# A change to a kernel

A Trainium2 kernel in raw Bass. Each change is traced through the code before it is run; then its result is given, and at the end why.

## The inputs

From the reference program:

~~~python
kernel_name = 'mk_adaln_ffn_d2_seqx_r4_0ea196'
~~~

The reference program's inputs, by name, type and shape:

~~~text
x: float32 [8, 512, 256]
itok_B_0_8: int32 [8]
itok_B_0_7: int32 [8]
L0_cond_W1: float32 [10, 256, 64]
L0_cond_b1: float32 [10, 64]
L0_cond_W2: float32 [10, 64, 256]
L0_cond_b2: float32 [10, 256]
L0_cond_gamma: float32 [10, 256]
L0_cond_beta: float32 [10, 256]
L0_ffn_W1: float32 [1024, 256]
L0_ffn_b1: float32 [1024]
L0_ffn_W2: float32 [256, 1024]
L0_ffn_b2: float32 [256]
L1_cond_weight: float32 [8, 256, 256]
L1_cond_bias: float32 [8, 256]
L1_ffn_w1: float32 [1024, 256]
L1_ffn_conv_w: float32 [1024, 1, 3]
L1_ffn_conv_b: float32 [1024]
L1_ffn_w2: float32 [256, 1024]
~~~

## The kernel

This version passes the check below. Parts that the changes do not touch are left out, as marked.

~~~python
from contextlib import ExitStack
import numpy as np
import concourse.bass as bass
from concourse import mybir
ALU = mybir.AluOpType
ACT = mybir.ActivationFunctionType
AX_X = mybir.AxisListType.X
F32 = mybir.dt.float32
F16 = mybir.dt.float16
BF16 = mybir.dt.bfloat16
I32 = mybir.dt.int32
U16 = mybir.dt.uint16
P = 128
OFFSET = 1536.0
ROUND = float(3 << 22) + 0x6600
QMAX = 127.0
INTEGER = float(3 << 22)
UNIT = 2.0 ** -24
QEPS = 1e-5
LN_EPS = 1e-5
def build_program(nc, t):
    B, S, D = t["x"].shape
    H = t["w1a"].shape[1]
# ... lines 24 to 27 left out
    KH = H // P
    TB = S // P
# ... lines 30 to 33 left out
    assert TB == 4 and KD == 2 and KH == 8 and S == 512 and A == 64 and B % 2 == 0
    with ExitStack() as ctx:
        def sb(name, shape, dt=F32):
            return ctx.enter_context(nc.sbuf_tensor(name, shape, dt))
        def sem(name):
            return ctx.enter_context(nc.semaphore(name))
        def sems(name, n):
            return [sem(f"{name}{k}") for k in range(n)]
        def wait(eng, s, n):
            if isinstance(n, int) and n <= 0:
                return
            eng.wait_ge(s, n)
# ... lines 46 to 56 left out
        raw_all = sb("raw_all", [P, 4, KD * H])
        raw = [raw_all[:, n, :] for n in range(4)]
        tern = [sb(f"tern{n}", [P, KD * H], BF16) for n in range(4)]
        wsum = sb("wsum", [P, 4])
        tiny = sb("tiny", [P, 1])
        ws = sb("ws", [P, 4])
# ... lines 63 to 68 stand in the diff
        convb = sb("convb", [P, KH])
        w_up0 = tern[0][:, :].rearrange("p (k h) -> p k h", k=KD)
        w_dn0 = tern[1][:, :].rearrange("p (k d) -> p k d", k=KH)
        w_up1 = tern[2][:, :].rearrange("p (k h) -> p k h", k=KD)
        w_dn1 = tern[3][:, :].rearrange("p (k d) -> p k d", k=KH)
        x2T = sb("x2T", [P, TB, KD, P])
        xT = [sb("xT", [P, KD, S]), x2T[:, :, :, :].rearrange("p a k c -> p (a k c)").rearrange("p (k s) -> p k s", k=KD)]
# ... lines 76 to 83 left out
        dqb = [sb(f"dqb{k}", [P, S]) for k in range(2)]
        mid_all = [sb(f"mid{k}", [P, 2 * S + 1]) for k in range(2)]
        hT = sb("hT", [A + 1, S])
# ... lines 87 to 101 left out
        qc = sb("qc", [P, 2, 4, 32], BF16)
        qT = [sb(f"qT{k}", [P, 2, KD, P], BF16) for k in range(2)]
        qcT = [sb(f"qcT{k}", [P, 2, P], BF16) for k in range(2)]
# ... lines 105 to 113 stand in the diff
        r1 = [sb(f"r1_{k}", [P, H], F16) for k in range(TB)]
        q1T = [sb(f"q1T{k}", [P, KH, P], BF16) for k in range(TB)]
        b1row, b1rest = g1[1], g1[0]
        xs = sb("xs", [P, PAIRS, 2, D])
        lowb = mid_all[0][:, 0:H].bitcast(BF16)
        junk = mid_all[1][:, 0:H].bitcast(BF16)
# ... lines 120 to 132 left out
        PAIR = TB // 2
        s_const = sem("s_const")
        s_ident = sem("s_ident")
        s_ones = sem("s_ones")
        s_hone = sem("s_hone")
        s_raw = sems("s_raw", 4)
# ... lines 139 to 144 stand in the diff
        s_b1z = sem("s_b1z")
        s_ldb1 = sem("s_ldb1")
        s_ldid = sem("s_ldid")
# ... lines 148 to 165 left out
        s_nmean = sems("s_nmean", PAIR)
# ... lines 167 to 179 left out
        s_qT = sem("s_qT")
        s_zqT = sems("s_zqT", PAIR)
        s_xb = sem("s_xb")
# ... lines 183 to 189 stand in the diff
        s_q1T = sems("s_q1T", TB)
        s_dn = sem("s_dn")
        s_down = sem("s_down")
        s_x1 = sems("s_x1", PAIR)
# ... lines 194 to 197 left out
        def tokens(b):
            return xs[:, PAIR * b:PAIR * (b + 1), :, :].rearrange("p n a d -> p (n a) d")
# ... lines 200 to 204 left out
        SP2 = S + 2
        amy = sb("amy", [P, TB])
        sy = sb("sy", [P, TB])
        qsy = sb("qsy", [P, TB])
# ... lines 209 to 225 stand in the diff
        wideT = {k: q1T[k] for k in (2, 3)}
        def wide_bits(b, k):
            return b == B - 1 and k >= 2
        def silu_out(b, k):
# ... lines 230 to 235 stand in the diff
        dq2 = [sb(f"dq2_{k}", [P, 2]) for k in range(PAIR)]
        down2_out = sb("down2_out", [P, TB, D])
        mid = [mid_all[k][:, 1:2 * S + 1].rearrange("p (r s) -> p r s", r=2) for k in range(2)]
        BANK_D2 = 1
        KT = KH // 2
# ... lines 241 to 252 left out
        p_dq2 = sem("p_dq2")
# ... lines 254 to 268 left out
        p_mid = sem("p_mid")
        p_first = sem("p_first")
        p_sum = sem("p_sum")
        p_cT = sems("p_cT", TB)
        p_silu = sems("p_silu", TB)
        p_am2 = sem("p_am2")
        p_s2 = sem("p_s2")
        p_qs2 = sems("p_qs2", TB)
        p_r2 = sems("p_r2", TB)
# ... lines 278 to 280 left out
        p_part = sems("p_part", PAIR)
        p_q2T = sems("p_q2T", TB)
        p_dn = sems("p_dn", TB)
        p_o = sems("p_o", PAIR)
# ... lines 285 to 287 left out
        def on(op, b, *k):
            if 0 <= b < B:
                op(b, *k)
# ... lines 291 to 296 left out
        def tile(b, j):
            return TB * b + j + 1
        def pair(b, p):
            return PAIR * b + p + 1
# ... lines 301 to 315 left out
        def _(sp):
# ... lines 317 to 339 left out
            def transpose1(b, j):
                sp.wait_ge(s_r1[j], b + 1)
                wait(sp, s_dn, tile(b - 1, j))
                sp.dma_start_transpose(q1T[j][:, :, :].bitcast(U16), r1[j][:, :].bitcast(U16)).then_inc(s_q1T[j], 16)
# ... lines 344 to 356 left out
            def transpose2(b, k):
# ... lines 358 to 361 left out
                sp.dma_start_transpose(q2T[k][:, :, :], r2[k][:, :].bitcast(U16)).then_inc(p_q2T[k], 16)
            def transpose_y(b):
                sp.wait_ge(p_ry[0], b + 1)
                sp.wait_ge(p_ry[1], b + 1)
                wait(sp, p_up, KH * (b - 1))
# ... lines 367 to 426 left out
        def _(act):
# ... lines 428 to 441 left out
            def scaled_weights(n):
                act.wait_ge(s_wsc, 2 * n + 2)
# ... lines 444 to 455 left out
            def bias_leading():
                act.wait_ge(s_wsc, 2)
# ... lines 458 to 519 left out
            def dequant_down1(b, k):
                act.wait_ge(s_dn, tile(b, 2 + k))
                act.wait_ge(s_dq1, pair(b, 1))
                wait(act, s_x1[1], b)
                act.activation(down[:, k, :], bank(BANK_DN)[:, k * D:(k + 1) * D], ACT.Copy,
                               scale=dq1[1][:, k:k + 1]).then_inc(s_down, 1)
# ... lines 526 to 537 left out
            def lead_scales(b):
# ... lines 539 to 542 left out
                wait(act, p_a, KH * (b - 1))
# ... lines 544 to 552 left out
            def silu(b, k):
                act.wait_ge(p_cT[k], b + 1)
                if wide_bits(b, k):
                    act.wait_ge(p_cT[TB - 1], b)
                else:
                    if b == 0 and k < 2:
                        act.wait_ge(s_r1[k + 2], B)
                    wait(act, p_r2[(k + 2) % TB], b + 1 if k >= 2 else b)
                act.activation(silu_out(b, k), bank(bank_c(b, k), 2), ACT.Silu).then_inc(p_silu[k], 1)
            def round2(b, k):
                act.wait_ge(p_qs2[k], b + 1)
                if b == 0:
                    act.wait_ge(s_q1T[k], 16 * B)
                wait(act, p_q2T[k], 16 * b)
                act.activation(r2[k][:, :], silu_out(b, k), ACT.Copy, scale=qs2[k][:, 0:1]) \
                    .then_inc(p_r2[k], 1)
            def round_wide(k):
                act.wait_ge(p_qs2[k], B)
# ... lines 571 to 577 left out
            def dequant2(b, k):
                act.wait_ge(p_dn[k], b + 1)
                act.wait_ge(p_dq2, pair(b, k // 2))
                wait(act, p_o[k // 2], b)
                act.activation(down2_out[:, k, :], bank(BANK_D2)[:, (k % 2) * D:(k % 2 + 1) * D], ACT.Copy,
                               scale=dq2[k // 2][:, k % 2:k % 2 + 1]).then_inc(p_part[k // 2], 1)
# ... lines 584 to 642 left out
        def _(pool):
# ... lines 644 to 658 left out
            def bias_table():
                pool.wait_ge(s_ldid, 16)
                pool.tensor_tensor(subjects[:, :], id32[:, 32:32 + NS], id32[:, 64:64 + NS], ALU.add).then_inc(s_subj, 1)
                pool.wait_ge(s_subj, 1)
                pool.tensor_tensor(subjects[:, :], subjects[:, :], id32[:, 96:96 + NS], ALU.add).then_inc(s_subj, 1)
# ... lines 664 to 685 left out
            def residual(b, p):
                n = PAIR * b + p
                if b == 0:
                    pool.wait_ge(s_ldb2, 16)
                pool.wait_ge(s_xx, pair(b, p))
                pool.tensor_tensor(xs[:, n, :, :], xs[:, n, :, :],
                                   b2f[:, :].unsqueeze(1).to_broadcast([P, 2, D]), ALU.add).then_inc(s_xb, 1)
# ... lines 693 to 708 left out
            def scale_of_up1(b, p):
                if b == 0:
                    pool.wait_ge(s_wsc, 1)
                pool.wait_ge(s_sz, pair(b, p))
                wait(pool, s_gelu, tile(b - 1, 2 * p + 1))
                pool.tensor_scalar(dqz[p][:, :], sz[p][:, :], ws[:, 0:1], 0.0, ALU.mult, ALU.add).then_inc(s_dqz, 1)
# ... lines 715 to 731 stand in the diff
                pool.wait_ge(s_down, 2 * b + 2)
                pool.wait_ge(s_xb, pair(b, 1))
                pool.tensor_tensor(xs[:, n, :, :], xs[:, n, :, :], down[:, :, :], ALU.add).then_inc(s_x1[1], 1)
            def spread_of_up(b):
                wait(pool, p_bc, b)
                pool.wait_ge(p_sy, b + 1)
# ... lines 738 to 745 stand in the diff
                if b == 0:
# ... lines 747 to 773 stand in the diff
                pool.tensor_scalar(wide[k][:, HH:H], silu_out(B - 1, k)[:, HH:H], qs2[k][:, 0:1], ROUND, ALU.mult, ALU.add) \
                    .then_inc(p_wide[1], 1)
            def add2(b, p):
                pool.wait_ge(p_part[p], 2 * b + 2)
                n = PAIR * b + p
                pool.tensor_tensor(xs[:, n, :, :], xs[:, n, :, :], down2_out[:, 2 * p:2 * p + 2, :], ALU.add) \
                    .then_inc(p_o[p], 1)
# ... lines 781 to 787 stand in the diff
                on(middle_tap, s, 0)
                on(middle_tap, s, 1)
                on(add2, s - 3, 1)
                on(tap_sum, s, 0)
                on(scale_of_down, s - 2, 1)
                on(middle_tap, s, 2)
                on(middle_tap, s, 3)
                on(middle_tap, s, 4)
                on(spread_of_up, s + 1)
                on(tap_sum, s, 1)
                on(middle_tap, s, 5)
                on(middle_tap, s, 6)
            def first():
                negative_mean(0, 0); residual(0, 0); negative_mean(0, 1); residual(0, 1)
                inverse_deviation(0, 0); inverse_deviation(0, 1); bias_rest(); split_scales(0, 0); negative_mean(1, 0)
                scale_of_up1(0, 0); residual(1, 0); inverse_deviation(1, 0); negative_mean(1, 1); split_scales(0, 1)
                residual(1, 1); clipped_weights(1); inverse_deviation(1, 1); scale_of_up1(0, 1); negative_mean(2, 0)
                residual(2, 0); split_scales(1, 0); round1(0, 0); inverse_deviation(2, 0); negative_mean(2, 1)
                residual(2, 1); scale_of_up1(1, 0); round1(0, 1); split_scales(1, 1); inverse_deviation(2, 1)
                round1(0, 2); negative_mean(3, 0); scale_of_down1(0, 0); round1(0, 3)
                scale_of_down1(0, 1); split_scales(2, 0); scale_of_up1(1, 1); inverse_deviation(3, 0); residual(3, 0)
                round1(1, 0); scale_of_up1(2, 0); clipped_weights(2); negative_mean(3, 1); split_scales(2, 1)
                round1(1, 1); negative_mean(4, 0); clipped_weights(3); round1(1, 2); inverse_deviation(3, 1)
                scale_of_up1(2, 1); round1(1, 3); scale_of_down1(1, 0); split_scales(3, 0); scale_of_down1(1, 1)
                inverse_deviation(4, 0); round1(2, 0); scale_of_up1(3, 0); negative_mean(4, 1); round1(2, 1)
                split_scales(3, 1); add_down1(0); bias_table(); inverse_deviation(4, 1); negative_mean(5, 0)
                round1(2, 2); scale_of_down1(2, 0); scale_of_up1(3, 1); negative_mean(5, 1); scale_of_down1(2, 1)
                round1(2, 3); inverse_deviation(5, 0); residual(3, 1); round1(3, 0); split_scales(4, 0); round1(3, 1)
                add_down1(1); inverse_deviation(5, 1); scale_of_up1(4, 0); scale_of_down1(3, 0); negative_mean(6, 0)
                round1(3, 2); split_scales(4, 1); scale_of_up1(4, 1); round1(3, 3); add_down1(2); negative_mean(6, 1)
                inverse_deviation(6, 0); split_scales(5, 0); round1(4, 0); scale_of_up1(5, 0); split_scales(5, 1)
                inverse_deviation(6, 1); negative_mean(7, 0); scale_of_down1(3, 1); round1(4, 1); round1(4, 2)
                residual(4, 0); scale_of_up1(5, 1); scale_of_down1(4, 0); negative_mean(7, 1); round1(4, 3)
                split_scales(6, 0); add_down1(3); inverse_deviation(7, 0); round1(5, 0); inverse_deviation(7, 1)
                residual(4, 1); scale_of_down1(4, 1); scale_of_up1(6, 0); round1(5, 1); split_scales(6, 1)
                round1(5, 2); scale_of_up1(6, 1); scale_of_down1(5, 0); residual(5, 0); round1(5, 3)
                split_scales(7, 0); round1(6, 0); scale_of_down1(5, 1); split_scales(7, 1); scale_of_up1(7, 0)
                add_down1(4); round1(6, 1); spread_of_up(0); round1(6, 2); residual(5, 1); scale_of_up1(7, 1)
                scale_of_down1(6, 0); round1(6, 3); residual(6, 0); round1(7, 0); middle_tap(0, 0)
# ... lines 827 to 836 stand in the diff
                round2(7, 0); round2(7, 1); add2(6, 0); scale_of_down(7, 0); round_wide(2); scale_of_down(7, 1)
                add2(6, 1); round_wide(3)
            run(first, slot2, ending)
# ... lines 840 to 845 stand in the diff
                dve.tensor_scalar(chosen[:, :], langs[:, :], row_of[:, 0:1], None, ALU.is_equal).then_inc(s_chosen, 1)
            def weight_scale(n):
                dve.wait_ge(s_wtot, n + 1)
                dve.tensor_scalar(ws[:, n:n + 1], psum[:, BANK_TOTAL[n], n:n + 1], 1.0 / NW, QEPS, ALU.mult, ALU.max) \
                    .then_inc(s_wsc, 1)
                dve.wait_ge(s_wsc, 2 * n + 1)
# ... lines 852 to 857 stand in the diff
                dve.tensor_scalar(lowb, raw[n], nthr[:, n:n + 1], None, ALU.is_lt).then_inc(s_low, 1)
                dve.wait_ge(s_low, n + 1)
# ... lines 860 to 864 left out
            def add_adapted(b, p):
                dve.wait_ge(s_admm, pair(b, p))
                if b == 0:
                    dve.wait_ge(s_ldx0[p], 16)
                else:
                    dve.wait_ge(s_ldx[b % 2], 16 * ((b + 1) // 2))
                wait(dve, s_zg, pair(b - 1, p))
                wait(dve, s_ssq, pair(b - 1, p))
                for k in range(2):
                    ins = dve.scalar_tensor_tensor(out=xx[p][:, k, :],
                                                   in0=bank(bank_adapted(b, p))[:, k * D:(k + 1) * D],
                                                   scalar=1.0, in1=xs[:, PAIR * b + p, k, :], op0=ALU.mult,
                                                   op1=ALU.add, accum_out=sums[p][:, k:k + 1])
                ins.then_inc(s_xx, 1)
            def centre(b, p):
                dve.wait_ge(s_nmean[p], b + 1)
                dve.wait_ge(s_gb, b + 1)
                wait(dve, s_z, pair(b, p - 1))
                for k in range(2):
                    ins = dve.scalar_tensor_tensor(out=zg[:, k, :], in0=xx[p][:, k, :], scalar=nmean[p][:, k:k + 1],
                                                   in1=gam, op0=ALU.add, op1=ALU.mult)
                ins.then_inc(s_zg, 1)
            def normalise(b, p):
                dve.wait_ge(s_zg, pair(b, p))
                dve.wait_ge(s_rstd, pair(b, p))
                wait(dve, s_rz, pair(b - 1, p))
                for k in range(2):
                    ins = dve.scalar_tensor_tensor(out=z[p][:, k, :], in0=zg[:, k, :], scalar=rstd[p][:, k:k + 1],
                                                   in1=bet, op0=ALU.mult, op1=ALU.add)
                ins.then_inc(s_z, 1)
            def absmax_z(b, p):
                dve.wait_ge(s_z, pair(b, p))
                dve.tensor_reduce(amz[p][:, :], z[p][:, :, :], AX_X, ALU.max, apply_absolute_value=True) \
                    .then_inc(s_amz, 1)
            def scale_z(b, p):
                dve.wait_ge(s_amz, pair(b, p))
                wait(dve, s_dqz, pair(b - 1, p))
                for k in range(2):
                    ins = dve.tensor_scalar(sz[p][:, k:k + 1], amz[p][:, k:k + 1], QEPS,
                                            1.0 / QMAX if b < Z0 else 1.0 / (QMAX * UNIT), ALU.max, ALU.mult)
                ins.then_inc(s_sz, 1)
            def inverse_z(b, p):
                dve.wait_ge(s_sz, pair(b, p))
                wait(dve, s_qc, pair(b - 1, p))
                wait(dve, s_rz, pair(b - 1, p))
# ... lines 910 to 926 stand in the diff
                dve.wait_ge(s_dq1, pair(b, 0))
                dve.scalar_tensor_tensor(out=xs[:, PAIR * b, k, :], in0=bank(BANK_DN)[:, k * D:(k + 1) * D],
                                         scalar=dq1[0][:, k:k + 1], in1=xs[:, PAIR * b, k, :],
                                         op0=ALU.mult, op1=ALU.add).then_inc(s_x1[0], 1)
            def pads():
                dve.wait_ge(s_const, 32)
                dve.memset(apad[:, :, 0:1], 0.0)
                dve.memset(apad[:, :, S + 1:S + 2], 0.0).then_inc(p_pad, 1)
            def absmax_y(b, k):
                dve.wait_ge(p_lin[k], b + 1)
                dve.tensor_reduce(amy[:, 2 * k:2 * k + 2], bank(bank_y(b, k)).rearrange("p (a d) -> p a d", a=2), AX_X,
                                  ALU.max, apply_absolute_value=True).then_inc(p_amy, 1)
            def scale_y(b):
                wait(dve, p_dqy, b)
                dve.wait_ge(p_amy, 2 * b + 2)
                for k in range(TB):
                    ins = dve.tensor_scalar(sy[:, k:k + 1], amy[:, k:k + 1], QEPS, 1.0 / (QMAX * UNIT), ALU.max, ALU.mult)
                ins.then_inc(p_sy, 1)
            def inverse_y(b):
                dve.wait_ge(p_sy, b + 1)
                wait(dve, p_ry[0], b)
                wait(dve, p_ry[1], b)
                dve.reciprocal(qsy[:, :], sy[:, :]).then_inc(p_qsy, 1)
            def dequant(b, f):
                dve.wait_ge(p_up, KH * b + f + 1)
                dve.wait_ge(p_bce, b + 1)
                wait(dve, p_mid, KH * (b - 1) + f + 1)
                dve.tensor_tensor(apad[:, f, 1:S + 1], bank(BANK_U[(KH * b + f) % 3]), dqb[b % 2][:, :], ALU.mult) \
                    .then_inc(p_a, 1)
            def first_tap(b, f):
                dve.wait_ge(p_last, KH * b + f + 1)
                dve.wait_ge(p_a, KH * b + f + 1)
                wait(dve, p_cT[TB - 1], b - 1)
                dve.scalar_tensor_tensor(out=conv[b % 2][:, f, :], in0=apad[:, f, 0:S],
                                         scalar=taps[:, f, 0:1], in1=bank(BANK_U[(KH * b + f) % 3]),
# ... lines 962 to 979 stand in the diff
                dve.scalar_tensor_tensor(out=tokens(b)[:, k, :], in0=bank(BANK_D2)[:, (k % 2) * D:(k % 2 + 1) * D],
                                         scalar=dq2[k // 2][:, k % 2:k % 2 + 1], in1=tokens(b)[:, k, :],
                                         op0=ALU.mult, op1=ALU.add).then_inc(p_part[k // 2], 1)
            def untranspose_wide(k):
                dve.wait_ge(p_wideT[1], k - 1)
                wait(dve, p_dn[k], B - 1)
                dve.tensor_scalar(wideT[k][:, KT:KH, :].rearrange("p f c -> p (f c)"),
                                  bank16(BANK_W[k, 1], F16)[:, 0:KT * P], OFFSET, None, ALU.subtract).then_inc(p_wideTe[1], 1)
            def slot2(s):
                on(dequant, s - 1, 5)
                on(scale2, s - 2, 0)
                on(first_tap, s - 1, 4)
                on(inverse2, s - 2, 0)
                on(dequant, s - 1, 6)
                on(first_tap, s - 1, 5)
                on(absmax2, s - 2, 1)
                on(dequant, s - 1, 7)
                on(scale2, s - 2, 1)
                on(first_tap, s - 1, 6)
# ... lines 999 to 1005 stand in the diff
                on(dequant, s, 2)
                on(first_tap, s, 0)
                on(first_tap, s, 1)
                on(absmax2, s - 2, 3)
                on(absmax_y, s + 1, 0)
                on(dequant, s, 3)
                on(first_tap, s, 2)
                on(scale2, s - 2, 3)
                on(inverse2, s - 2, 3)
                on(dequant, s, 4)
                on(first_tap, s, 3)
                on(absmax_y, s + 1, 1)
                on(scale_y, s + 1)
                on(inverse_y, s + 1)
                on(absmax2, s - 1, 0)
            def first():
                choose_languages(); add_adapted(0, 0); add_adapted(0, 1); centre(0, 0); weight_scale(0); ternary(0)
# ... lines 1023 to 1074 stand in the diff
        @block.tensor
        def _(pe):
# ... lines 1077 to 1082 left out
            def weight_total(n):
                pe.wait_ge(s_wsum, n + 1)
                wait(pe, s_wsc, 2 * n - 1)
# ... lines 1086 to 1106 left out
            def adapter_in(b):
# ... lines 1108 to 1113 left out
                if totals:
                    pe.wait_ge(s_wsc, 2 * totals[-1] + 1)
# ... lines 1116 to 1147 left out
            def up1(b, j):
                p, k = j // 2, j % 2
                if b == 0:
                    pe.wait_ge(s_tern[0], 1)
                    pe.wait_ge(s_b1, 5)
                    if j > 0:
                        pe.wait_ge(s_wsc, 4)
# ... lines 1155 to 1199 left out
            def linear(b, k):
# ... lines 1201 to 1203 left out
                if k == 0:
                    if b == 0:
                        pe.wait_ge(s_z, PAIRS)
                    elif b == 1:
                        pe.wait_ge(s_qT, PAIR * Z0)
# ... lines 1209 to 1223 left out
            def spread_scales(b):
                pe.wait_ge(p_dqy, b + 1)
                pe.wait_ge(p_ry[1], b + 1)
                for k in range(TB):
# ... lines 1228 to 1230 left out
            def up(b, f):
                if b == 0 and f == 0:
                    pe.wait_ge(s_gelu, tile(B - 1, TB - 2))
                    pe.wait_ge(s_tern[2], 1)
                pe.wait_ge(p_yT, 16 * (b + 1))
                g = KH * b + f
                wait(pe, p_first, g - 2)
                for k in range(KD):
                    ins = pe.matmul(bank(BANK_U[g % 3]), w_up1[:, k, f * P:(f + 1) * P],
                                    ryT[b % 2][:, :, k, :].bitcast(F16), start=(k == 0), stop=(k == KD - 1))
# ... lines 1241 to 1247 stand in the diff
                        pe.wait_ge(s_gelu, tile(B - 1, TB - 1))
                if b < B - 1:
                    if k == 0:
                        wait(pe, p_silu[TB - 1], b)
                    else:
                        pe.wait_ge(p_silu[k - 1], b + 1)
                elif k == 0:
                    pe.wait_ge(p_silu[TB - 1], b)
                elif k == 1:
# ... lines 1257 to 1266 stand in the diff
                    ins = pe.matmul(block, middle(b, f)[:, k * P:(k + 1) * P], id32[:, :], start=False,
                                    stop=True, is_transpose=True)
                ins.then_inc(p_cT[k], 1)
            def down2(b, k):
# ... lines 1271 to 1273 left out
                if k == 0:
                    wait(pe, p_part[PAIR - 1], 2 * b)
# ... lines 1276 to 1280 left out
                if wide_bits(b, k):
                    for h in range(2):
                        pe.wait_ge(p_wideTe[h], k - 1)
                        for f in range(h * KT, (h + 1) * KT):
                            ins = pe.matmul(o, wideT[k][:, f, :], w_dn1[:, f, :], start=(f == 0), stop=(f == KH - 1))
                else:
                    pe.wait_ge(p_q2T[k], 16 * (b + 1))
                    for f in range(KH):
                        ins = pe.matmul(o, q2T[k][:, f, :].bitcast(F16), w_dn1[:, f, :], start=(f == 0), stop=(f == KH - 1))
                ins.then_inc(p_dn[k], 1)
            def transpose_wide(k, h):
# ... lines 1292 to 1294 left out
                elif (k, h) == (2, 1):
                    pe.wait_ge(p_first, KH * B)
# ... lines 1297 to 1363 left out
def kernel(x, itok_B_0_8, itok_B_0_7, L0_cond_W1, L0_cond_b1, L0_cond_W2, L0_cond_b2, L0_cond_gamma,
# ... lines 1365 to 1371 left out
    B, S, D = x.shape
# ... lines 1373 to 1403 left out
~~~

## The check

Each version is built for the chip and then run in the instruction-level simulator with its race detector on. The run must end, and the outputs must be finite and agree with the reference within bounds. A version can fail by a data race, a semaphore race, a deadlock, NaN or inf, wrong values, a read of memory that it has not written, or a refusal by the build. The simulator fills memory that was never written with NaN and refuses most reads of bytes that still belong to an earlier tile.

## Change 1, to the kernel above

~~~diff
--- before.py
+++ after.py
@@ -63,6 +63,8 @@
         thr = sb("thr", [P, 4])
         nthr = sb("nthr", [P, 4])
         iws = sb("iws", [P, 4])
+        wsu = sb("wsu", [P, 4])
+        wsq = sb("wsq", [P, 4])
         bias9b = sb("bias9b", [P, H], BF16)
         b2f = sb("b2f", [P, D + 1])[:, 1:D + 1]
         taps = sb("taps", [P, KH, 3])
@@ -105,9 +107,9 @@
         zq = [sb(f"zq{k}", [P, 2 * KD + 2, P], U16) for k in range(2)]
         zqT = [sb(f"zqT{k}", [P, 2 * KD + 2, P], U16) for k in range(2)]
         Z0 = 2
-        g1 = [sb(f"g1_{k}", [P, H]) for k in range(2)]
-        am1 = [sb(f"am1_{k}", [P, 1]) for k in range(2)]
-        s1 = [sb(f"s1_{k}", [P, 2]) for k in range(2)]
+        g1_all = [sb(f"g1_{k}", [P, H + 1]) for k in range(2)]
+        g1 = [g1_all[k][:, 0:H] for k in range(2)]
+        am1 = [sb(f"am1_{n}", [P, 2]) for n in range(4)]
         qs1 = [sb(f"qs1_{k}", [P, 1]) for k in range(2)]
         dq1 = [sb(f"dq1_{k}", [P, 2]) for k in range(2)]
         down = sb("down", [P, 2, D])
@@ -139,6 +141,8 @@
         s_wsum = sem("s_wsum")
         s_wtot = sem("s_wtot")
         s_wsc = sem("s_wsc")
+        s_wsq = sem("s_wsq")
+        s_least = sem("s_least")
         s_low = sem("s_low")
         s_tern = sems("s_tern", 4)
         s_b1 = sem("s_b1")
@@ -183,7 +187,6 @@
         s_up = sem("s_up")
         s_gelu = sem("s_gelu")
         s_am1 = sem("s_am1")
-        s_s1 = sem("s_s1")
         s_qs1 = sem("s_qs1")
         s_dq1 = sem("s_dq1")
         s_r1 = sems("s_r1", TB)
@@ -209,17 +212,16 @@
         dqy = sb("dqy", [P, TB])
         ry = sb("ry", [P, TB, D], F16)
         ryT = [sb(f"ryT{k}", [P, TB, KD, P], U16) for k in range(2)]
-        mid_last = [sb(f"mid_last{k}", [P, S]) for k in range(2)]
-        def turned(b):
-            return KH - 2 if b == B - 1 else KH - 1
+        mid_last = [sb(f"mid_last{k}", [P, 2, S]) for k in range(2)]
+        KS = KH - 2
         def middle(b, f):
-            return mid[f // 2 % 2][:, f % 2, :] if f < KH - 1 else mid_last[b % 2][:, :]
+            return mid[((TB - 1) * b + f // 2) % 2][:, f % 2, :] if f < KS else mid_last[b % 2][:, f - KS, :]
         apad = sb("apad", [P, KH, SP2])
         conv = [raw_all[:, 2 * k:2 * k + 2, :].rearrange("p a (f s) -> p (a f) s", s=S) for k in range(2)]
         r2 = r1
         q2T = [q1T[k][:, :, :].bitcast(U16) for k in range(TB)]
-        am2 = [sb(f"am2_{k}", [P, 1]) for k in range(TB)]
-        s2 = [sb(f"s2_{k}", [P, 2]) for k in range(PAIR)]
+        am2 = [sb(f"am2_{n}", [P, 2]) for n in range(4)]
+        s2 = [sb(f"s2_{k}", [P, 1]) for k in range(TB)]
         qs2 = [sb(f"qs2_{k}", [P, 1]) for k in range(TB)]
         spare = conv[B % 2]
         wide = {k: spare[:, 4 + 2 * (k - 2):6 + 2 * (k - 2), :].rearrange("p f s -> p (f s)") for k in (2, 3)}
@@ -230,6 +232,10 @@
             if wide_bits(b, k):
                 return spare[:, 2 * (k - 2):2 * (k - 1), :].rearrange("p f s -> p (f s)")
             return g1[k % 2][:, :]
+        def by_pool(b, k):
+            return k < 2 if b == B - 1 else k == 2
+        def scales2(b, k):
+            return 3 * b + k + 1 - (k > 2) if b < B - 1 else 3 * b + k - 1
         def bank_c(b, k):
             return 3 if b == B - 1 and k % 2 == 1 else 5
         BANK_W = {(2, 0): 0, (2, 1): 7, (3, 0): 2, (3, 1): 5}
@@ -715,17 +721,17 @@
             def round1(b, j):
                 pool.wait_ge(s_qs1, tile(b, j))
                 wait(pool, s_q1T[j], 16 * b)
-                pool.tensor_scalar(r1[j][:, :], g1[j % 2][:, :], qs1[j % 2][:, 0:1], 0.0, ALU.mult, ALU.add) \
+                pool.tensor_scalar(r1[j][:, :], g1[j % 2][:, :], qs1[j % 2][:, 0:1], QMAX * UNIT, ALU.mult, ALU.mult) \
                     .then_inc(s_r1[j], 1)
             def scale_of_down1(b, p):
                 if b == 0:
-                    pool.wait_ge(s_wsc, 3)
-                pool.wait_ge(s_s1, tile(b, 2 * p + 1))
+                    pool.wait_ge(s_wsq, 1)
+                pool.wait_ge(s_am1, tile(b, 2 * p + 1))
                 if p == 0:
                     wait(pool, s_x1[0], 2 * b)
                 else:
                     wait(pool, s_down, 2 * b)
-                pool.tensor_scalar(dq1[p][:, :], s1[p][:, :], ws[:, 1:2], 0.0, ALU.mult, ALU.add) \
+                pool.tensor_scalar(dq1[p][:, :], am1[2 * (b % 2) + p][:, :], wsu[:, 1:2], 0.0, ALU.mult, ALU.add) \
                     .then_inc(s_dq1, 1)
             def add_down1(b):
                 n = PAIR * b + 1
@@ -738,8 +744,11 @@
                 pool.tensor_scalar(dqy[:, :], sy[:, :], ws[:, 2:3], 0.0, ALU.mult, ALU.add).then_inc(p_dqy, 1)
             def scale_of_down(b, p):
                 wait(pool, p_part[p], 2 * b)
-                pool.wait_ge(p_s2, tile(b, 2 * p + 1))
-                pool.tensor_scalar(dq2[p][:, :], s2[p][:, :], ws[:, 3:4], 0.0, ALU.mult, ALU.add) \
+                if b == 0:
+                    pool.wait_ge(s_wsq, 2)
+                pool.wait_ge(p_am2, tile(b, 2 * p + 1))
+                w = wsq if wide_bits(b, 2 * p) else wsu
+                pool.tensor_scalar(dq2[p][:, :], am2[2 * (b % 2) + p][:, :], QEPS, w[:, 3:4], ALU.max, ALU.mult) \
                     .then_inc(p_dq2, 1)
             def middle_tap(b, f):
                 pool.wait_ge(p_a, KH * b + f + 1)
@@ -747,27 +756,24 @@
                     pool.wait_ge(s_const, 32)
                     pool.wait_ge(s_tern[3], 1)
                     pool.wait_ge(s_wsum, 4)
-                if f < KH - 1:
-                    wait(pool, p_sum, TB * b + f // 2 - 1)
+                if f < KS:
+                    wait(pool, p_sum, (TB - 1) * b + f // 2 - 1)
                 else:
                     wait(pool, p_cT[TB - 1], b - 1)
                 pool.tensor_scalar(middle(b, f), apad[:, f, 1:S + 1], taps[:, f, 1:2],
                                    convb[:, f:f + 1], ALU.mult, ALU.add).then_inc(p_mid, 1)
             def tap_sum(b, q):
-                if 2 * q >= turned(b):
-                    return
                 c = conv[b % 2]
-                n = min(2, turned(b) - 2 * q)
-                pool.wait_ge(p_first, KH * b + 2 * q + n)
-                pool.wait_ge(p_mid, KH * b + 2 * q + n)
-                pool.tensor_tensor(c[:, 2 * q:2 * q + n, :], c[:, 2 * q:2 * q + n, :],
-                                   mid[q % 2][:, 0:n, :], ALU.add).then_inc(p_sum, 1)
+                pool.wait_ge(p_first, KH * b + 2 * q + 2)
+                pool.wait_ge(p_mid, KH * b + 2 * q + 2)
+                pool.tensor_tensor(c[:, 2 * q:2 * q + 2, :], c[:, 2 * q:2 * q + 2, :], mid[((TB - 1) * b + q) % 2][:, :, :],
+                                   ALU.add).then_inc(p_sum, 1)
             def round2(b, k):
                 pool.wait_ge(p_qs2[k], b + 1)
                 if b == 0:
                     pool.wait_ge(s_q1T[k], 16 * B)
                 wait(pool, p_q2T[k], 16 * b)
-                pool.tensor_scalar(r2[k][:, :], silu_out(b, k), qs2[k][:, 0:1], 0.0, ALU.mult, ALU.add) \
+                pool.tensor_scalar(r2[k][:, :], silu_out(b, k), qs2[k][:, 0:1], QMAX * UNIT, ALU.mult, ALU.mult) \
                     .then_inc(p_r2[k], 1)
             def round_wide(k):
                 pool.wait_ge(p_qs2[k], B)
@@ -781,7 +787,6 @@
             def slot2(s):
                 on(tap_sum, s - 1, 2)
                 on(middle_tap, s - 1, 7)
-                on(tap_sum, s - 1, 3)
                 on(scale_of_down, s - 2, 0)
                 on(add2, s - 3, 0)
                 on(round2, s - 2, 2)
@@ -827,10 +832,10 @@
                 scale_of_down1(6, 1); middle_tap(0, 1); add_down1(5); tap_sum(0, 0); round1(7, 1); spread_of_up(1)
                 middle_tap(0, 2); scale_of_down1(7, 0); middle_tap(0, 3); middle_tap(0, 4); tap_sum(0, 1)
                 middle_tap(0, 5); middle_tap(0, 6); tap_sum(0, 2); scale_of_down1(7, 1); round1(7, 2)
-                middle_tap(0, 7); tap_sum(0, 3); residual(6, 1); residual(7, 0); middle_tap(1, 0); round1(7, 3)
+                middle_tap(0, 7); residual(6, 1); residual(7, 0); middle_tap(1, 0); round1(7, 3)
                 spread_of_up(2); middle_tap(1, 1); middle_tap(1, 2); add_down1(6); middle_tap(1, 3); tap_sum(1, 0)
                 tap_sum(1, 1); middle_tap(1, 4); scale_of_down(0, 0); middle_tap(1, 5); middle_tap(1, 6)
-                tap_sum(1, 2); tap_sum(1, 3); middle_tap(1, 7); round2(0, 2); middle_tap(2, 0); residual(7, 1)
+                tap_sum(1, 2); middle_tap(1, 7); round2(0, 2); middle_tap(2, 0); residual(7, 1)
                 middle_tap(2, 1); scale_of_down(0, 1); middle_tap(2, 2); tap_sum(2, 0); middle_tap(2, 3)
                 spread_of_up(3); tap_sum(2, 1); middle_tap(2, 4); middle_tap(2, 5); middle_tap(2, 6); add_down1(7)
             def ending():
@@ -840,6 +845,9 @@
         @block.vector
         def _(dve):
             dve.memset(hT[A:A + 1, :], 1.0).then_inc(s_hone, 1)
+            for k in range(2):
+                ins = dve.memset(g1_all[k][:, H:H + 1], QEPS)
+            ins.then_inc(s_least, 1)
             def choose_languages():
                 dve.wait_ge(s_langs, 16)
                 dve.wait_ge(s_rowof, 1)
@@ -852,6 +860,10 @@
                 dve.tensor_scalar(thr[:, n:n + 1], ws[:, n:n + 1], 0.5, None, ALU.mult)
                 dve.tensor_scalar(nthr[:, n:n + 1], ws[:, n:n + 1], -0.5, None, ALU.mult)
                 dve.reciprocal(iws[:, n:n + 1], ws[:, n:n + 1]).then_inc(s_wsc, 1)
+                if n % 2 == 1:
+                    dve.tensor_scalar(wsq[:, n:n + 1], ws[:, n:n + 1], 1.0 / QMAX, None, ALU.mult)
+                    dve.tensor_scalar(wsu[:, n:n + 1], ws[:, n:n + 1], 1.0 / (QMAX * UNIT), None, ALU.mult) \
+                        .then_inc(s_wsq, 1)
             def ternary(n):
                 dve.wait_ge(s_wsc, 2 * n + 2)
                 dve.wait_ge(s_raw[n], 16)
@@ -910,17 +922,15 @@
                 dve.reciprocal(qsz[p][:, :], sz[p][:, :]).then_inc(s_qsz, 1)
             def absmax1(b, j):
                 dve.wait_ge(s_gelu, tile(b, j))
-                dve.tensor_reduce(am1[j % 2][:, :], g1[j % 2][:, :], AX_X, ALU.max, apply_absolute_value=True) \
+                if b == 0:
+                    dve.wait_ge(s_least, 1)
+                wait(dve, s_dq1, pair(b - 2, j // 2))
+                dve.tensor_reduce(am1[2 * (b % 2) + j // 2][:, j % 2:j % 2 + 1], g1_all[j % 2][:, :], AX_X, ALU.max, apply_absolute_value=True) \
                     .then_inc(s_am1, 1)
-            def scale1(b, j):
+            def inverse1(b, j):
                 dve.wait_ge(s_am1, tile(b, j))
-                wait(dve, s_dq1, pair(b - 1, j // 2))
-                dve.tensor_scalar(s1[j // 2][:, j % 2:j % 2 + 1], am1[j % 2][:, :], QEPS, 1.0 / (QMAX * UNIT), ALU.max, ALU.mult) \
-                    .then_inc(s_s1, 1)
-            def inverse1(b, j):
-                dve.wait_ge(s_s1, tile(b, j))
                 wait(dve, *before(s_r1, b, j, 2))
-                dve.reciprocal(qs1[j % 2][:, :], s1[j // 2][:, j % 2:j % 2 + 1]).then_inc(s_qs1, 1)
+                dve.reciprocal(qs1[j % 2][:, :], am1[2 * (b % 2) + j // 2][:, j % 2:j % 2 + 1]).then_inc(s_qs1, 1)
             def final1(b, k):
                 dve.wait_ge(s_dn, tile(b, k))
                 dve.wait_ge(s_xb, pair(b, 0))
@@ -962,18 +972,23 @@
                                          op0=ALU.mult, op1=ALU.add).then_inc(p_first, 1)
             def absmax2(b, k):
                 dve.wait_ge(p_silu[k], b + 1)
-                dve.tensor_reduce(am2[k][:, :], silu_out(b, k), AX_X, ALU.max, apply_absolute_value=True) \
+                wait(dve, p_dq2, pair(b - 2, k // 2))
+                g = g1_all[k % 2][:, :] if by_pool(b, k) else silu_out(b, k)
+                dve.tensor_reduce(am2[2 * (b % 2) + k // 2][:, k % 2:k % 2 + 1], g, AX_X, ALU.max, apply_absolute_value=True) \
                     .then_inc(p_am2, 1)
             def scale2(b, k):
                 dve.wait_ge(p_am2, tile(b, k))
-                wait(dve, p_dq2, pair(b - 1, k // 2))
-                dve.tensor_scalar(s2[k // 2][:, k % 2:k % 2 + 1], am2[k][:, :], QEPS,
+                dve.tensor_scalar(s2[k][:, :], am2[2 * (b % 2) + k // 2][:, k % 2:k % 2 + 1], QEPS,
                                   1.0 / QMAX if wide_bits(b, k) else 1.0 / (QMAX * UNIT), ALU.max, ALU.mult) \
                     .then_inc(p_s2, 1)
             def inverse2(b, k):
-                dve.wait_ge(p_s2, TB * b + k + 1)
+                if by_pool(b, k):
+                    dve.wait_ge(p_am2, tile(b, k))
+                else:
+                    dve.wait_ge(p_s2, scales2(b, k))
                 wait(dve, p_r2[k], b)
-                dve.reciprocal(qs2[k][:, :], s2[k // 2][:, k % 2:k % 2 + 1]).then_inc(p_qs2[k], 1)
+                s = am2[2 * (b % 2) + k // 2][:, k % 2:k % 2 + 1] if by_pool(b, k) else s2[k][:, :]
+                dve.reciprocal(qs2[k][:, :], s).then_inc(p_qs2[k], 1)
             def final2(b, k):
                 dve.wait_ge(p_dn[k], b + 1)
                 dve.wait_ge(p_dq2, pair(b, k // 2))
@@ -999,7 +1014,6 @@
                 on(inverse2, s - 2, 1)
                 on(absmax2, s - 2, 2)
                 on(first_tap, s - 1, 7)
-                on(scale2, s - 2, 2)
                 on(inverse2, s - 2, 2)
                 on(dequant, s, 0)
                 on(dequant, s, 1)
@@ -1023,52 +1037,52 @@
                 normalise(0, 0); absmax_z(0, 0); scale_z(0, 0); inverse_z(0, 0); centre(0, 1); add_adapted(1, 0)
                 normalise(0, 1); weight_scale(1); absmax_z(0, 1); add_adapted(1, 1); scale_z(0, 1); inverse_z(0, 1)
                 bias_last(); centre(1, 0); normalise(1, 0); absmax_z(1, 0); scale_z(1, 0); add_adapted(2, 0)
-                inverse_z(1, 0); centre(1, 1); absmax1(0, 0); add_adapted(2, 1); scale1(0, 0); inverse1(0, 0)
-                normalise(1, 1); absmax_z(1, 1); scale_z(1, 1); absmax1(0, 1); scale1(0, 1); weight_scale(2)
-                inverse1(0, 1); inverse_z(1, 1); absmax1(0, 2); scale1(0, 2); inverse1(0, 2); centre(2, 0)
+                inverse_z(1, 0); centre(1, 1); absmax1(0, 0); add_adapted(2, 1); inverse1(0, 0)
+                normalise(1, 1); absmax_z(1, 1); scale_z(1, 1); absmax1(0, 1); weight_scale(2)
+                inverse1(0, 1); inverse_z(1, 1); absmax1(0, 2); inverse1(0, 2); centre(2, 0)
                 normalise(2, 0); absmax_z(2, 0); add_adapted(3, 0); centre(2, 1); absmax1(0, 3); add_adapted(3, 1)
-                scale1(0, 3); scale_z(2, 0); inverse1(0, 3); inverse_z(2, 0); normalise(2, 1); absmax_z(2, 1)
-                absmax1(1, 0); weight_scale(3); scale1(1, 0); centre(3, 0); final1(0, 0); scale_z(2, 1)
-                inverse1(1, 0); normalise(3, 0); inverse_z(2, 1); absmax_z(3, 0); absmax1(1, 1); scale1(1, 1)
+                scale_z(2, 0); inverse1(0, 3); inverse_z(2, 0); normalise(2, 1); absmax_z(2, 1)
+                absmax1(1, 0); weight_scale(3); centre(3, 0); final1(0, 0); scale_z(2, 1)
+                inverse1(1, 0); normalise(3, 0); inverse_z(2, 1); absmax_z(3, 0); absmax1(1, 1)
                 add_adapted(4, 0); final1(0, 1); inverse1(1, 1); absmax1(1, 2); scale_z(3, 0); inverse_z(3, 0)
-                scale1(1, 2); centre(3, 1); inverse1(1, 2); absmax1(1, 3); pads(); scale1(1, 3)
-                add_adapted(4, 1); inverse1(1, 3); absmax1(2, 0); normalise(3, 1); final1(1, 0); scale1(2, 0)
-                inverse1(2, 0); absmax1(2, 1); scale1(2, 1); final1(1, 1); inverse1(2, 1); absmax_z(3, 1)
+                centre(3, 1); inverse1(1, 2); absmax1(1, 3); pads()
+                add_adapted(4, 1); inverse1(1, 3); absmax1(2, 0); normalise(3, 1); final1(1, 0)
+                inverse1(2, 0); absmax1(2, 1); final1(1, 1); inverse1(2, 1); absmax_z(3, 1)
                 scale_z(3, 1); inverse_z(3, 1); centre(4, 0); normalise(4, 0); add_adapted(5, 0); absmax1(2, 2)
-                centre(4, 1); add_adapted(5, 1); scale1(2, 2); absmax_z(4, 0); inverse1(2, 2); absmax1(2, 3)
-                normalise(4, 1); scale_z(4, 0); absmax_z(4, 1); inverse_z(4, 0); scale1(2, 3); inverse1(2, 3)
-                final1(2, 0); absmax1(3, 0); centre(5, 0); scale1(3, 0); scale_z(4, 1); inverse1(3, 0); absmax1(3, 1)
-                normalise(5, 0); final1(2, 1); scale1(3, 1); inverse_z(4, 1); inverse1(3, 1); absmax_z(5, 0)
-                add_adapted(6, 0); absmax1(3, 2); scale1(3, 2); inverse1(3, 2); absmax1(3, 3)
-                centre(5, 1); normalise(5, 1); scale1(3, 3); add_adapted(6, 1); scale_z(5, 0); inverse1(3, 3)
+                centre(4, 1); add_adapted(5, 1); absmax_z(4, 0); inverse1(2, 2); absmax1(2, 3)
+                normalise(4, 1); scale_z(4, 0); absmax_z(4, 1); inverse_z(4, 0); inverse1(2, 3)
+                final1(2, 0); absmax1(3, 0); centre(5, 0); scale_z(4, 1); inverse1(3, 0); absmax1(3, 1)
+                normalise(5, 0); final1(2, 1); inverse_z(4, 1); inverse1(3, 1); absmax_z(5, 0)
+                add_adapted(6, 0); absmax1(3, 2); inverse1(3, 2); absmax1(3, 3)
+                centre(5, 1); normalise(5, 1); add_adapted(6, 1); scale_z(5, 0); inverse1(3, 3)
                 absmax_z(5, 1); absmax1(4, 0); final1(3, 0); centre(6, 0); inverse_z(5, 0); absmax1(4, 1)
-                scale_z(5, 1); scale1(4, 0); inverse_z(5, 1); inverse1(4, 0); normalise(6, 0); scale1(4, 1)
+                scale_z(5, 1); inverse_z(5, 1); inverse1(4, 0); normalise(6, 0)
                 absmax_z(6, 0); add_adapted(7, 0); scale_z(6, 0); final1(3, 1); inverse_z(6, 0); inverse1(4, 1)
-                centre(6, 1); absmax1(4, 2); scale1(4, 2); inverse1(4, 2); normalise(6, 1); add_adapted(7, 1)
-                absmax1(4, 3); scale1(4, 3); inverse1(4, 3); absmax_z(6, 1); scale_z(6, 1); centre(7, 0)
-                inverse_z(6, 1); absmax1(5, 0); scale1(5, 0); inverse1(5, 0); final1(4, 0); absmax1(5, 1)
-                normalise(7, 0); final1(4, 1); centre(7, 1); scale1(5, 1); normalise(7, 1); inverse1(5, 1)
-                absmax1(5, 2); scale1(5, 2); absmax_z(7, 0); inverse1(5, 2); absmax_z(7, 1); absmax1(5, 3)
-                scale_z(7, 0); inverse_z(7, 0); scale1(5, 3); scale_z(7, 1); inverse_z(7, 1); inverse1(5, 3)
-                absmax_y(0, 0); absmax1(6, 0); final1(5, 0); scale1(6, 0); inverse1(6, 0); absmax1(6, 1); scale1(6, 1)
-                absmax_y(0, 1); scale_y(0); final1(5, 1); inverse_y(0); inverse1(6, 1); absmax1(6, 2); scale1(6, 2)
-                inverse1(6, 2); absmax1(6, 3); scale1(6, 3); inverse1(6, 3); absmax1(7, 0); scale1(7, 0)
-                inverse1(7, 0); absmax1(7, 1); scale1(7, 1); absmax1(7, 2); dequant(0, 0); inverse1(7, 1)
+                centre(6, 1); absmax1(4, 2); inverse1(4, 2); normalise(6, 1); add_adapted(7, 1)
+                absmax1(4, 3); inverse1(4, 3); absmax_z(6, 1); scale_z(6, 1); centre(7, 0)
+                inverse_z(6, 1); absmax1(5, 0); inverse1(5, 0); final1(4, 0); absmax1(5, 1)
+                normalise(7, 0); final1(4, 1); centre(7, 1); normalise(7, 1); inverse1(5, 1)
+                absmax1(5, 2); absmax_z(7, 0); inverse1(5, 2); absmax_z(7, 1); absmax1(5, 3)
+                scale_z(7, 0); inverse_z(7, 0); scale_z(7, 1); inverse_z(7, 1); inverse1(5, 3)
+                absmax_y(0, 0); absmax1(6, 0); final1(5, 0); inverse1(6, 0); absmax1(6, 1)
+                absmax_y(0, 1); scale_y(0); final1(5, 1); inverse_y(0); inverse1(6, 1); absmax1(6, 2)
+                inverse1(6, 2); absmax1(6, 3); inverse1(6, 3); absmax1(7, 0)
+                inverse1(7, 0); absmax1(7, 1); absmax1(7, 2); dequant(0, 0); inverse1(7, 1)
                 dequant(0, 1); first_tap(0, 0); final1(6, 0); dequant(0, 2); first_tap(0, 1); dequant(0, 3)
                 absmax_y(1, 0); absmax_y(1, 1); scale_y(1); first_tap(0, 2); inverse_y(1); final1(6, 1)
-                first_tap(0, 3); dequant(0, 4); dequant(0, 5); first_tap(0, 4); dequant(0, 6); scale1(7, 2)
-                first_tap(0, 5); dequant(0, 7); inverse1(7, 2); absmax1(7, 3); first_tap(0, 6); scale1(7, 3)
+                first_tap(0, 3); dequant(0, 4); dequant(0, 5); first_tap(0, 4); dequant(0, 6)
+                first_tap(0, 5); dequant(0, 7); inverse1(7, 2); absmax1(7, 3); first_tap(0, 6)
                 first_tap(0, 7); absmax_y(2, 0); inverse1(7, 3); dequant(1, 0); dequant(1, 1); first_tap(1, 0)
                 dequant(1, 2); absmax_y(2, 1); dequant(1, 3); scale_y(2); first_tap(1, 1); inverse_y(2)
                 first_tap(1, 2); final1(7, 0); absmax2(0, 0); dequant(1, 4); first_tap(1, 3); dequant(1, 5)
                 final1(7, 1); first_tap(1, 4); scale2(0, 0); absmax2(0, 1); inverse2(0, 0); dequant(1, 6)
                 first_tap(1, 5); scale2(0, 1); dequant(1, 7); first_tap(1, 6); absmax_y(3, 0); inverse2(0, 1)
-                dequant(2, 0); dequant(2, 1); first_tap(1, 7); absmax2(0, 2); first_tap(2, 0); scale2(0, 2)
+                dequant(2, 0); dequant(2, 1); first_tap(1, 7); absmax2(0, 2); first_tap(2, 0)
                 first_tap(2, 1); inverse2(0, 2); dequant(2, 2); dequant(2, 3); absmax2(0, 3); absmax_y(3, 1)
                 scale2(0, 3); scale_y(3); inverse2(0, 3); dequant(2, 4); inverse_y(3); first_tap(2, 2)
                 first_tap(2, 3); absmax2(1, 0)
             def ending():
-                scale2(7, 0); inverse2(7, 0); absmax2(7, 1); scale2(7, 1); inverse2(7, 1); absmax2(7, 2); scale2(7, 2)
+                inverse2(7, 0); absmax2(7, 1); inverse2(7, 1); absmax2(7, 2); scale2(7, 2)
                 inverse2(7, 2); absmax2(7, 3); scale2(7, 3); inverse2(7, 3); final2(7, 0); untranspose_wide(2)
                 final2(7, 1); final2(7, 2); untranspose_wide(3); final2(7, 3)
             run(first, slot2, ending)
@@ -1241,7 +1255,7 @@
                 ins.then_inc(p_up, 1)
             def transpose_conv(b, k):
                 if k == 0:
-                    pe.wait_ge(p_sum, TB * b + (turned(b) + 1) // 2)
+                    pe.wait_ge(p_sum, (TB - 1) * (b + 1))
                     pe.wait_ge(p_first, KH * (b + 1))
                     pe.wait_ge(p_mid, KH * (b + 1))
                     if b == 0:
@@ -1257,10 +1271,10 @@
                     pe.wait_ge(p_first, KH * B)
                 else:
                     pe.wait_ge(p_silu[k - 2], b + 1)
-                for f in range(turned(b)):
+                for f in range(KS):
                     pe.transpose(bank(bank_c(b, k) + f // KT)[:, (f % KT) * P:(f % KT + 1) * P],
                                  conv[b % 2][:, f, k * P:(k + 1) * P], id32[:, :])
-                for f in range(turned(b), KH):
+                for f in range(KS, KH):
                     block = bank(bank_c(b, k) + f // KT)[:, (f % KT) * P:(f % KT + 1) * P]
                     pe.matmul(block, conv[b % 2][:, f, k * P:(k + 1) * P], id32[:, :], start=True, stop=False,
                               is_transpose=True)
~~~

### Trace

**Step 1. Hunks in order.**
- New `wsu`, `wsq` [P,4].
- `g1` becomes columns 0:H of `g1_all` [P,H+1]. `am1` becomes four [P,2] buffers, and `s1` goes.
- Semaphores: `s_wsq` and `s_least` added, `s_s1` removed.
- `mid_last` holds two blocks. `turned` becomes the constant `KS`=6, and `mid` slots rotate on 3b+f//2. `am2` is four [P,2], `s2` four [P,1].
- New `by_pool` and `scales2`.
- Pool: `round1`/`round2` multiply twice; `scale_of_down1`/`scale_of_down` read `am1`/`am2`; `tap_sum` covers q=0..2.
- DVE: memset of column H; `wsq`/`wsu` writes; `scale1` and some `scale2` dropped; `absmax1`/`absmax2` wait on dq counts.
- PE: `p_sum` target 3(b+1); six plain transposes and two accumulated ones.

**Step 2. Is column H written before `absmax1` reads it, and does it survive?** `dve.memset(g1_all[k][:, H:H + 1], QEPS)` writes both, and the second increments `s_least`. `absmax1` at b=0 waits `s_least` 1. Printed writers go through `g1[...]`, which stops at H, as do the aliases `b1row, b1rest = g1[1], g1[0]`. The extra element floors the maximum at 1e-5, replacing the dropped `ALU.max`. Every later `absmax2` read follows on the same queue.

**Step 3. Does the down-1 arithmetic still agree?** Before: s1 = max/(127u), qs1 = 1/s1, dq1 = s1·ws. Now: qs1 = 1/max, `round1` multiplies by qs1 and then by 127u, and dq1 = max·`wsu[1]` with wsu = ws/(127u). These are the same products up to fp32 rounding, and the full-scale value still rounds to 127u in fp16. The operands are one [P,1] pointer and one immediate, already mixed on this engine.

**Step 4. `wsu`/`wsq` before use.** In `weight_scale(1)` the DVE waits `s_wsc` ≥ 3 before the thresholds, so `ws` has landed when `wsq` and `wsu` read it. `s_wsq` reaches 1 at n=1 and 2 at n=3. `scale_of_down1(0,p)` waits 1; `scale_of_down(0,p)` waits 2. The increment sits on `wsu`, the second of two on a queue that the Trainium skill's PSUM page calls strict FIFO. The first use of `wsq` is at b=7, far later.

**Step 5. Can `am1` be overwritten while Pool reads it?** Buffer 2(b%2)+p returns at b+2. `absmax1(b,j)` waits `s_dq1` ≥ pair(b-2,p). For (2,0) that is 1, and for (7,3) it is pair(5,1)=12. `s_dq1` rises once per (b,p), and Pool's printed order is (0,0),(0,1),…,(7,1). `scale_of_down1` waits `s_am1` ≥ tile(b,2p+1), so both columns are written. `inverse1` waits `s_am1` tile(b,j) for its read after write. No overlap remains.

**Step 6. Do these new waits close a cycle in `first`?**
- `absmax1(2,0)` needs `scale_of_down1(0,0)`. Pool precedes it with `negative_mean(3,0)`, fed by `add_adapted(3,0)`, which is earlier on DVE.
- `absmax1(3,0)` needs count 3. Pool first does `negative_mean(4,0)` and `scale_of_up1(2,1)`; `add_adapted(4,0)` and `scale_z(2,1)` are earlier on DVE.
- `absmax1(4,0)` needs 5. `negative_mean(5,0)`, `split_scales(3,1)` and `round1(2,2)` are fed by `add_adapted(5,0)`, `inverse_z(3,1)` and `inverse1(2,2)`, all earlier.
- `absmax1(5,2)` needs 8, but `final1(4,0)` before it already needs 9.
- `absmax1(7,2)` needs 12. `round1(6,0)` and `split_scales(7,0)` come first; `inverse1(6,0)` and `inverse_z(7,0)` are earlier.

No printed edge points back.

**Step 7. Does `by_pool` match the engine that rounds?** Pool calls `round2(0,2)` in `first`, `on(round2, s - 2, 2)` in slots, and `round2(7,0); round2(7,1)` at the end. `by_pool` gives k=2 for b<7 and k<2 for b=7. ACT's `round2` keeps `scale=qs2` alone and needs the folded form from `scale2`; its call list is left out, but the remaining tiles are 0, 1 and 3. Wide tiles use `scale2` with 1/QMAX, as `ROUND` needs.

**Step 8. Do the `p_s2` counts hold?** `scale2` runs for k=0,1,3 at b=0..6, then (7,2),(7,3). `scales2(0,3)`=3, `scales2(3,0)`=10, `scales2(6,3)`=21, `scales2(7,2)`=22, `scales2(7,3)`=23. The lists issue exactly these, in this order. `inverse2(7,0)` waits `p_am2` ≥ 29, and `absmax2(7,0)` is the 29th.

**Step 9. `dq2` and `am2` reuse.** `scale_of_down` computes max(am2,QEPS)·w, harmless where the floor is already in. At b=7, p=1, `wide_bits(7,2)` picks `wsq`, matching 1/QMAX; p=0 picks `wsu`. `absmax2(b,k)` waits pair(b-2,k//2), so Pool has finished with that buffer. In slot s, `absmax2(s-1,0)` needs `scale_of_down(s-3,0)`, which Pool issues in slot s-1. `silu_out` for `by_pool` tiles is `g1[k%2]`, so `g1_all[k % 2]` names the same data plus the floor.

**Step 10. `mid` rotation.** Pair i=3b+q uses slot i%2. `middle_tap` waits `p_sum` ≥ i-1, meaning pair i-2 is summed. At b=0, f=4 it waits 1. At b=1, f=0 (i=3, slot 1) it waits 2, and f=2 (slot 0) waits 3, supplied by `tap_sum(0,2)`, which precedes it on Pool. Before `middle_tap(1,4)` (≥4) Pool issues `tap_sum(1,0)`. At b=7, f=4 (i=23) waits 22, which `tap_sum(7,0)` supplies in slot 7. Pool never waits on a later Pool instruction here.

**Step 11. `mid_last` and PE accumulation.** Blocks f=6,7 are never in `tap_sum`; PE adds them. `middle_tap` waits `p_cT[3]` ≥ b-1, so batch b-2's four transposes have read that parity. PE waits `p_sum` 3(b+1), `p_first` and `p_mid` 8(b+1). Does `start=True` for block 7 spoil block 6 in the same bank? It clears bits, not data, as the skill's PSUM page says, and block 6's `start=False` partner has already issued. The overwrite-forever behaviour there concerns 1- and 2-byte transposes; these are fp32.

**Step 12. Space and names.** Growth is about 4.2 KiB per partition, mostly `mid_last`; hidden allocations prevent a total. Printed uses of `s_s1`, `s1` and `turned` are all replaced; hidden uses cannot be checked.

**Step 13. Weighing.** No printed line leads to a fault. The riskiest new access is the two-batch reuse of `am1`/`am2` against Pool, closed by `wait(dve, s_dq1, pair(b - 2, j // 2))` and its `p_dq2` twin. What remains is unseen space or names. The forecast is a pass.

Verdict before the run: it passes the check (chance of passing: 87 in 100).

### Result

The version passed the check.

## Why change 1 passed

A near version deadlocked:

~~~text
DeadlockException: Deadlock detected!
simulate(): machine quiescent with 10 timeline(s) still parked — deadlock:
  Core 0: DVE waits for PL, PL waits for DVE.
  Core 0: DVE is stuck at I-3337 (TensorReduce, kernel.py:928): s_dq1 (Sem168) is 13 and must be >= 14. PL I-2218 (TensorScalarPtr, kernel.py:734) would add 1, but comes 4 instructions after I-2213, where PL is stuck; 2 more instructions would add to it.
  Core 0: PL is stuck at I-2213 (EventSemaphore, just before kernel.py:763): p_a (Sem207) is 0 and must be >= 1. DVE I-3340 (TensorTensor, kernel.py:964) would add 1, but comes 2 instructions after I-3337, where DVE is stuck; 63 more instructions would add to it.
[cut]
~~~

From that version to this one (the hunks that bear on the fault; 6 others are left out):

~~~diff
--- before.py
+++ after.py
@@ -110,5 +110,5 @@
         g1_all = [sb(f"g1_{k}", [P, H + 1]) for k in range(2)]
         g1 = [g1_all[k][:, 0:H] for k in range(2)]
-        am1 = [sb(f"am1_{p}", [P, 2]) for p in range(2)]
+        am1 = [sb(f"am1_{n}", [P, 2]) for n in range(4)]
         qs1 = [sb(f"qs1_{k}", [P, 1]) for k in range(2)]
         dq1 = [sb(f"dq1_{k}", [P, 2]) for k in range(2)]
@@ -732,5 +732,5 @@
                 else:
                     wait(pool, s_down, 2 * b)
-                pool.tensor_scalar(dq1[p][:, :], am1[p][:, :], wsu[:, 1:2], 0.0, ALU.mult, ALU.add) \
+                pool.tensor_scalar(dq1[p][:, :], am1[2 * (b % 2) + p][:, :], wsu[:, 1:2], 0.0, ALU.mult, ALU.add) \
                     .then_inc(s_dq1, 1)
             def add_down1(b):
@@ -925,11 +925,11 @@
                 if b == 0:
                     dve.wait_ge(s_least, 1)
-                wait(dve, s_dq1, pair(b - 1, j // 2))
-                dve.tensor_reduce(am1[j // 2][:, j % 2:j % 2 + 1], g1_all[j % 2][:, :], AX_X, ALU.max, apply_absolute_value=True) \
+                wait(dve, s_dq1, pair(b - 2, j // 2))
+                dve.tensor_reduce(am1[2 * (b % 2) + j // 2][:, j % 2:j % 2 + 1], g1_all[j % 2][:, :], AX_X, ALU.max, apply_absolute_value=True) \
                     .then_inc(s_am1, 1)
             def inverse1(b, j):
                 dve.wait_ge(s_am1, tile(b, j))
                 wait(dve, *before(s_r1, b, j, 2))
-                dve.reciprocal(qs1[j % 2][:, :], am1[j // 2][:, j % 2:j % 2 + 1]).then_inc(s_qs1, 1)
+                dve.reciprocal(qs1[j % 2][:, :], am1[2 * (b % 2) + j // 2][:, j % 2:j % 2 + 1]).then_inc(s_qs1, 1)
             def final1(b, k):
                 dve.wait_ge(s_dn, tile(b, k))
~~~

The easiest place to break is the DVE wait that `absmax1` gained when `am1` took over from `s1`. Pool reads `am1` in `scale_of_down1`, so DVE must not overwrite it too early. Yet Pool issues `round1(7, 0); middle_tap(0, 0)` before `scale_of_down1(6, 1)`, and DVE issues `absmax1(7, 2); dequant(0, 0)` in that order.

In the near version `am1` had two buffers and the wait was `pair(b - 1, j // 2)`. For `absmax1(7, 2)` that is 14. The message shows `s_dq1` at 13, which is `scale_of_down1(6, 0)`. The increment to 14 lies behind I-2213, where Pool waits `p_a` >= 1, and that comes from DVE I-3340, behind the stuck I-3337. The instance names are worked out from the counts and printed lists.

With four buffers indexed `2 * (b % 2) + j // 2`, `wait(dve, s_dq1, pair(b - 2, j // 2))` asks 12. `scale_of_down1(5, 1)` supplies it before `middle_tap(0, 0)`, so DVE reaches `dequant(0, 0)`. It still orders the overwrite after Pool's read two batches back.

In the first kernel the `pair(b - 1, ...)` wait stood in `scale1`, and `scale1(7, 2)` came after `dequant(0, 6)`. The rule, from the code and message: a queue stopped at a wait issues nothing behind it.

The trace in hindsight. Step 6 decided it: it found that `absmax1(7,2)` needs 12 and traced what Pool issues before `scale_of_down1(5,1)`. Step 5 closed the other side, the overwrite of `am1`. No step's conclusion is stated falsely. The counts recheck: `pair(5, 1)` is 12, `scales2(6, 3)` is 21 and `scales2(7, 2)` is 22, and `middle_tap(7, 4)` waits 22. Step 7 rested on ACT's left-out `round2` call list, and step 12 on unseen allocations and unseen uses of the removed names. The result settles those for the build and the simulator only; a run on a chip is not run.

To carry over. When a change makes an earlier instruction on an in-order queue carry a buffer-reuse wait, find the increment that meets it in the other queue's printed order, and check that nothing ahead of it waits on something behind the new wait. Here a second buffer set moved the needed count from 14 to 12.
